# Graph neural network forward pass with neighbour sums and dense layers

A Trainium2 kernel in raw Bass, and a series of changes to it. Each change is traced through the code, then its result is given.

The kernel works on 12,500 nodes held as 98 blocks of 128 rows, with the edges in 1664 tiles of 128. `first_sum` builds a matrix of edge counts for each block in one of three slots `region[:, b, :]`, stores it to `counts_dram` and multiplies it with the three-part features in `H3`; `later_sum` reloads those matrices for the later sums. `check_counts` writes `flag`, and branches on it choose `general_sum`, which gathers and scatter-adds rows tile by tile, where the counts cannot be used. `gcn_dense` and `mlp` handle 14 units of 7 blocks through `stagger`, which interleaves the stages of several units on each engine. Inside a `Block` semaphores counted per block, unit or tile order the engines, and the ends of the `Block`s order one step behind another.

## The inputs

The reference program's inputs, by name, type and shape:

~~~text
x: float32 [12500, 64]
src: int32 [212500]
dst: int32 [212500]
L0_gnn_W_nuc: float32 [32, 128]
L0_gnn_b_nuc: float32 [128]
L0_gnn_W_surf: float32 [32, 128]
L0_gnn_b_surf: float32 [128]
L0_gnn_W_fuse: float32 [256, 64]
L0_gnn_b_fuse: float32 [64]
L1_gnn_WM1: float32 [64, 128]
L1_gnn_bM1: float32 [128]
L1_gnn_WM2: float32 [128, 128]
L1_gnn_bM2: float32 [128]
L1_gnn_WM3: float32 [128, 64]
L1_gnn_bM3: float32 [64]
L1_gnn_WU1: float32 [128, 128]
L1_gnn_bU1: float32 [128]
L1_gnn_WU2: float32 [128, 128]
L1_gnn_bU2: float32 [128]
L1_gnn_WU3: float32 [128, 64]
L1_gnn_bU3: float32 [64]
~~~

## The kernel

This version passes the check below. Parts that the changes do not touch are left out, as marked.

~~~python
from contextlib import ExitStack
import concourse.bass as bass
from concourse import mybir
ALU = mybir.AluOpType
ACT = mybir.ActivationFunctionType
F32 = mybir.dt.float32
F16 = mybir.dt.float16
BF16 = mybir.dt.bfloat16
F8 = mybir.dt.float8e4
I32 = mybir.dt.int32
U32 = mybir.dt.uint32
U8 = mybir.dt.uint8
AX = mybir.AxisListType.X
P = 128
NODES = 12500
EDGES = 212500
F = 64
H = 128
NB = -(-NODES // P)
LAST = NODES - (NB - 1) * P
TILES = 1664
WN = 4
WB = P // WN
NBW = -(-NB // 4) * 4
GROUPS = NBW * WB // P
GC = 5
KEYS = NB * WN
PAD_DST = 16383
SINK = PAD_DST + 1
SUMROWS = SINK + P
MAXDEG = 64.0
SHRINK = 0.97
FAR = float(1 << 22)
MIDDLE = (WN - 1) / 2
UB = 7
UNITS = NB // UB
UN = UB * P
PARTS = 3
EPS = 1e-5
class Chain:
    def __init__(self, eng, sem, base=0):
        self.eng, self.sem, self.base, self.n = eng, sem, base, 0
    def link(self, ins):
        self.n += 1
        ins.then_inc(self.sem, 1)
        self.eng.wait_ge(self.sem, self.base + self.n)
def stagger(eng, stages, count):
    depth = len(stages)
    def step(s, live):
        for k in reversed(range(depth)):
            if stages[k] and k in live:
                stages[k](s - k)
    for s in range(depth - 1):
        step(s, range(0, s + 1))
    with eng.Fori(depth - 1, count) as s:
        step(s, range(depth))
    for s in range(count, count + depth - 1):
        step(s, range(s - count + 1, depth))
def wait_apart(eng, *waits):
    for _, value in waits:
        eng.compute_val(value)
    eng.wait_ge(waits[0][0], 1)
    for sem, value in waits:
        eng.wait_ge(sem, value)
def over(col):
    return col.unsqueeze(2).broadcast_to((P, col.shape[1], F))
def each(row, blocks):
    return row[:, :].unsqueeze(1).broadcast_to((P, blocks, F))
def build(nc, a, out):
    with ExitStack() as ctx:
        def sb(name, shape, dt):
            return ctx.enter_context(nc.sbuf_tensor(name, shape, dt))
        def sem(name):
            return ctx.enter_context(nc.semaphore(name))
        counts_dram = nc.dram_tensor("counts_dram", (NB, P, NB * P), U8).ap()
        feat_dram = nc.dram_tensor("feat_dram", (NB * P, F), F32).ap()
        sum_dram = nc.dram_tensor("sum_dram", (SUMROWS, F), F32).ap()
        X = sb("X", [P, NB, F], F32)
# ... lines 79 to 89 left out
        iota_k = sb("iota_k", [P, KEYS], F16)
        flag = sb("flag", [1, 1], I32)
        w_fuse = sb("w_fuse", [P, 2, F], F32)
        w_gcn = sb("w_gcn", [F, 2 * H], F32)
# ... lines 94 to 106 left out
        def scratch(at, n, dt):
            return flat[:, at:at + 4 * n].bitcast(dt)
        x_blocks = a["x_blocks"].rearrange("(j p) f -> p j f", p=P)
        feat_blocks = feat_dram.rearrange("(j p) f -> p j f", p=P)
        sum_blocks = sum_dram[0:NB * P, :].rearrange("(j p) f -> p j f", p=P)
        dst_i = scratch(0, TILES, I32)
        lo_i = scratch(4 * TILES, TILES, I32)
        iota_i = Hf[:, 0:8, :].bitcast(I32).rearrange("p a b -> p (a b)")
        tri_i = Hf[:, 8:10, :].bitcast(I32).rearrange("p a b -> p (a b)")
# ... lines 116 to 121 left out
        with nc.psum_tensor("ps_deg", [P, 512], F32) as ps_deg, \
                nc.sbuf_tensor("hot_lo", [P, 16, P], BF16) as hot_lo, \
                nc.sbuf_tensor("hot_hi", [P, 16, NBW], BF16) as hot_hi:
# ... lines 125 to 127 left out
            step0 = sem("step0")
            lo_f = scratch(8 * TILES, TILES, F32)
            hi_f = scratch(12 * TILES, TILES, F32)
            loads = [(w_fuse[:, 0, :], a["W_fuse"][0:P, :]), (w_fuse[:, 1, :], a["W_fuse"][P:2 * P, :]),
                     (w_gcn[0:32, 0:H], a["W_nuc"]), (w_gcn[32:64, H:2 * H], a["W_surf"]),
# ... lines 133 to 137 left out
            with nc.Block() as block:
                @block.sync
                def _(sp):
                    sp.dma_start(dst_i, a["dst_grid"]).then_inc(edges_loaded, 16)
                    sp.dma_start(X[:, :, :], x_blocks).then_inc(x_loaded, 16)
                    sp.wait_ge(zeroed, 1)
                    for to, what in loads:
                        sp.dma_start(to, what).then_inc(weights_loaded, 16)
                    for to, name in columns:
                        sp.dma_start(to, a[name].rearrange("(p o) -> p o", o=1)).then_inc(weights_loaded, 16)
                    for to, name in rows:
                        sp.dma_start(to[:, :], a[name].partition_broadcast(P)) \
                            .then_inc(weights_loaded, 16)
                    sp.wait_ge(x_loaded, 16)
                    sp.wait_ge(weights_loaded, 16 * (len(loads) + len(columns) + len(rows)))
                @block.gpsimd
                def _(pool):
                    nc.gpsimd.iota(iota_i[:, 0:KEYS], pattern=[[1, KEYS]], base=0,
                                   channel_multiplier=0).then_inc(iotas_made, 1)
                    nc.gpsimd.iota(tri_i[:, 0:P], pattern=[[1, P]], base=0,
                                   channel_multiplier=-1).then_inc(iotas_made, 1)
                    nc.gpsimd.iota(win_i[:, 0:P], pattern=[[0, P // WB], [-WN, WB]], base=0,
                                   channel_multiplier=1).then_inc(iotas_made, 1)
                    nc.gpsimd.iota(base_i, pattern=[[WN * P, GROUPS]], base=0,
                                   channel_multiplier=WN).then_inc(iotas_made, 1)
                    nc.gpsimd.memset(w_gcn[:, :], 0.0).then_inc(zeroed, 1)
                    nc.gpsimd.memset(ones[:, :], 1.0)
                    nc.gpsimd.memset(H3[:, :, PARTS * F:PARTS * F + 2], 1.0)
                @block.vector
                def _(dve):
# ... lines 168 to 192 left out
                    one_hots(0, True)
                    with dve.Fori(1, TILES // 16) as i:
                        one_hots(i, False)
                @block.tensor
                def _(pe):
                    def count(i, first, last):
                        for g in range(4):
                            pe.wait_ge(hot_made, 4 * i + g + 1)
                            for s in range(4 * g, 4 * g + 4):
                                mm = nc.tensor.matmul(ps_deg[:, 0:NBW], hot_lo[:, s, :], hot_hi[:, s, :],
                                                      start=first and s == 0, stop=last and s == 15,
                                                      skip_group_check=True)
                            mm.then_inc(hot_used, 1)
                    count(0, True, False)
                    with pe.Fori(1, TILES // 16 - 1) as i:
                        count(i, False, False)
                    count(TILES // 16 - 1, False, True)
            with nc.psum_tensor("ps_win", [P, 512], F32) as ps_win, nc.psum_tensor("ps_col", [P, 512], F32) as ps_col, \
                    nc.psum_tensor("ps_key", [P, 2, 2, 512], F32) as ps_key, \
                    nc.sbuf_tensor("colsum", [P, 2, NBW], F32) as colsum, \
                    nc.sbuf_tensor("starts", [P, NBW], F32) as starts, \
                    nc.sbuf_tensor("row_i", [P, 2, GROUPS], I32) as row_i, \
                    nc.sbuf_tensor("row_of", [P, GROUPS], U32) as row_of:
# ... lines 216 to 227 left out
                with nc.Block() as block:
                    @block.tensor
                    def _(pe):
                        pe.wait_ge(deg_ready, 1)
                        nc.tensor.matmul(ps_win[:, 0:NBW], winsel[:, :], deg[:, :], start=True, stop=True)
                        nc.tensor.matmul(ps_col[:, 0:NBW], ones[:, :], deg[:, :], start=True,
                                         stop=True).then_inc(sums_ready, 1)
                        for c in range(GROUPS // GC):
                            pe.wait_ge(codes_made, c + 1)
                            if c >= 2:
                                pe.wait_ge(codes_read, c - 1)
                            for g in range(GC):
                                last = nc.tensor.transpose(
                                    ps_key[:, c % 2, g // 4, g % 4 * P:g % 4 * P + P], code[:, c % 2, g, :], ident[:, :])
                            last.then_inc(turned, 1)
                    @block.gpsimd
                    def _(pool):
                        pool.wait_ge(rows_ready, 1)
                        for c in range(GROUPS // GC):
                            if c >= 2:
                                pool.wait_ge(codes_made, c - 1)
                            for g in range(GC):
                                nc.gpsimd.indirect_dma_start(
                                    out=got[c % 2][:, g, :, :].rearrange("p r e -> p (r e)"), out_offset=None,
                                    in_=a["edge_rows"],
                                    in_offset=bass.IndirectOffsetOnAxis(
                                        ap=row_of[:, GC * c + g:GC * c + g + 1], axis=0)).then_inc(gathered[c], 16)
                    @block.scalar
                    def _(act):
                        act.wait_ge(var_ready, 1)
                        nc.scalar.activation(stat[:, 1, :], stat[:, 0, :], ACT.Sqrt).then_inc(std_ready, 1)
# ... lines 259 to 323 left out
        def scaled_features(tag):
            done = sem("scaled" + tag)
            with nc.Block() as block:
                @block.vector
                def _(dve):
                    nc.vector.tensor_tensor(Hf[:, :, :], X[:, :, :], over(dinv[:, :]),
                                            ALU.mult).then_inc(done, 1)
# ... lines 331 to 336 left out
                def _(act):
                    for k, (lo, up) in enumerate(cuts):
                        nc.scalar.activation(H3[:, lo:up, 0:F], Hf[:, lo:up, :], ACT.Copy).then_inc(hi_made, 1)
                    for k, (lo, up) in enumerate(cuts):
                        act.wait_ge(rest_made, k + 1)
                        nc.scalar.activation(H3[:, lo:up, F:2 * F], rest[:, lo:up, :], ACT.Copy).then_inc(mid_made, 1)
                @block.vector
                def _(dve):
                    for k, (lo, up) in enumerate(cuts):
                        dve.wait_ge(hi_made, k + 1)
                        nc.vector.tensor_tensor(rest[:, lo:up, :], Hf[:, lo:up, :], H3[:, lo:up, 0:F],
                                                ALU.subtract).then_inc(rest_made, 1)
                    for k, (lo, up) in enumerate(cuts):
                        dve.wait_ge(mid_made, k + 1)
                        nc.vector.tensor_tensor(H3[:, lo:up, 2 * F:3 * F], rest[:, lo:up, :], H3[:, lo:up, F:2 * F],
                                                ALU.subtract).then_inc(low_made, 1)
        def first_sum():
            RING, HOTS, LAG = 3, 8, 4
            PAIRS = WB // 2
            DVE_PAIRS = [5, 13]
            ACT_PAIRS = [k for k in range(PAIRS) if k not in DVE_PAIRS]
            with nc.psum_tensor("ps_cnt", [P, 2 * RING, 512], F32) as ps_cnt, \
                    nc.psum_tensor("ps_out", [P, 2, 512], F32) as ps_out, \
                    nc.sbuf_tensor("hot_k", [P, HOTS, KEYS], BF16) as hot_k, \
                    nc.sbuf_tensor("hot_l", [P, HOTS, P], BF16) as hot_l, \
                    nc.sbuf_tensor("win_cols", [P, 2, WB], F32) as win_cols, \
                    nc.sbuf_tensor("part_sum", [P, 3, F], F32) as part_sum:
                cols_copied, hots_made, pairs_made = sem("cols_copied"), sem("hots_made"), sem("pairs_made")
                act_evicted, dve_evicted = sem("act_evicted"), sem("dve_evicted")
                stored = [sem(f"counts_stored{b}") for b in range(3)]
                block_summed, block_taken, block_added = sem("block_summed"), sem("block_taken"), sem("block_added")
                def sums_of(b):
                    return ps_out[:, b % 2, 0:PARTS * F + 1]
# ... lines 370 to 372 left out
                def pair_out(b, k):
                    return counts8[b].rearrange("p h (w d) -> p w h d", d=WN)[:, 2 * k:2 * k + 2, :, :]
                def every_block(eng, body):
                    for b in range(3):
                        body(b, 0, b, b)
                    with eng.Fori(1, NB // 3) as i:
                        for b in range(3):
                            body(3 * i + b, i, b, 3)
                    for b in range(NB % 3):
                        body(NB // 3 * 3 + b, NB // 3, b, 3)
                with nc.Block() as block:
                    @block.sync
                    def _(sp):
                        def store(j, i, b, done):
                            wait_apart(sp, (act_evicted, len(ACT_PAIRS) * (j + 1)),
                                       (dve_evicted, len(DVE_PAIRS) * (j + 1)))
                            sp.dma_start(counts_dram[bass.ds(j, 1), :, :].rearrange("o p n -> (o p) n"),
                                         region[:, b, :]).then_inc(stored[b], 16)
                        every_block(sp, store)
                        for b in range(3):
                            sp.wait_ge(stored[b], 16 * (NB // 3 + (b < NB % 3)))
                    @block.vector
                    def _(dve):
                        def take_block(j, b):
                            dve.wait_ge(block_summed, j + 1)
                            nc.vector.tensor_copy(chk[:, bass.ds(j, 1)], sums_of(b)[:, PARTS * F:PARTS * F + 1])
                            nc.vector.tensor_reduce(part_sum[:, b, :],
# ... lines 400 to 408 left out
                        def make(j, i, b, done):
# ... lines 410 to 415 left out
                            if done == 3:
                                dve.wait_ge(stored[b], 16 * i)
                                dve.wait_ge(block_summed, j - 2)
                            for k in range(WB):
                                s = k % HOTS
# ... lines 421 to 434 left out
                    def _(act):
                        def evict(j, i, b, done):
                            if done == 3:
                                act.wait_ge(stored[b], 16 * i)
                                act.wait_ge(block_summed, j - 2)
                            for k in ACT_PAIRS:
                                wait_apart(act, (pairs_made, PAIRS * j + k + 1))
                                nc.scalar.activation(pair_out(b, k), pair_in(b, k), ACT.Copy,
                                                     scale=SHRINK, saturate=False).then_inc(act_evicted, 1)
                        every_block(act, evict)
                    @block.tensor
                    def _(pe):
# ... lines 447 to 451 left out
                        def sums(j, b, part):
                            for h in part:
                                mm = nc.tensor.matmul(sums_of(b), counts8[b][:, h, :], H3[:, h, 0:PARTS * F + 1],
                                                      start=h == 0, stop=h == NB - 1, skip_group_check=True)
                                if h == NB - 1:
                                    mm.then_inc(block_summed, 1)
                        def start_sums(j, b, done):
                            taken = [(block_taken, j if b == 0 else j - 1)] if done == 3 else []
                            wait_apart(pe, (act_evicted, len(ACT_PAIRS) * (j + 1)),
                                       (dve_evicted, len(DVE_PAIRS) * (j + 1)), *taken)
                        def make(j, i, b, done):
                            for k in range(WB):
# ... lines 464 to 480 left out
        def later_sum(tag, add):
            with nc.psum_tensor("ps_sum" + tag, [P, 3, 512], F32) as ps_sum, \
                    nc.sbuf_tensor("part_sum" + tag, [P, 3, F], F32) as part_sum:
                loaded = [sem(f"counts_loaded{b}{tag}") for b in range(3)]
                block_summed, block_taken, block_added = (sem(n + tag) for n in ("summed", "taken", "added"))
                def every_block(eng, body):
                    for b in range(3):
                        body(b, 0, b, True)
                    with eng.Fori(1, NB // 3) as i:
                        for b in range(3):
                            body(3 * i + b, i, b, False)
                    for b in range(NB % 3):
                        body(NB // 3 * 3 + b, NB // 3, b, False)
                with nc.Block() as block:
                    @block.sync
                    def _(sp):
                        def load(j, i, b, first):
                            if not first:
                                wait_apart(sp, (block_summed, j - 2))
                            sp.dma_start(region[:, b, :], counts_dram[bass.ds(j, 1), :, :]
                                         .rearrange("o p n -> (o p) n")).then_inc(loaded[b], 16)
                        every_block(sp, load)
                    @block.tensor
                    def _(pe):
                        def sums(j, i, b, first):
                            if first:
                                pe.wait_ge(loaded[b], 16)
                            else:
                                wait_apart(pe, (loaded[b], 16 * (i + 1)), (block_taken, j - 2))
                            for h in range(NB):
                                mm = nc.tensor.matmul(ps_sum[:, b, 0:PARTS * F], counts8[b][:, h, :],
                                                      H3[:, h, 0:PARTS * F], start=h == 0, stop=h == NB - 1)
                            mm.then_inc(block_summed, 1)
                        every_block(pe, sums)
                    @block.vector
                    def _(dve):
                        def take(j, i, b, first):
                            dve.wait_ge(block_summed, j + 1)
                            mine = Hf[:, bass.ds(j, 1), :].rearrange("p o f -> p (o f)")
                            parts = ps_sum[:, b, 0:PARTS * F].rearrange("p (t f) -> p f t", f=F)
                            to = part_sum[:, b, :] if add else mine
                            nc.vector.tensor_reduce(to, parts, AX, ALU.add).then_inc(block_taken, 1)
                            if add:
                                dve.wait_ge(block_taken, j + 1)
                                nc.vector.tensor_tensor(mine, mine, part_sum[:, b, :], ALU.add) \
                                    .then_inc(block_added, 1)
                        every_block(dve, take)
        def general_sum(tag, add):
            src_i = scratch(0, TILES, I32)
            dst_i = scratch(4 * TILES, TILES, I32)
            sum_thirds = sum_dram.rearrange("(c p n) f -> c p (n f)", c=3, p=P)
            zero = scratch(8 * TILES, SUMROWS // 3 // P * F, F32)
            with nc.psum_tensor("ps_dst" + tag, [P, 512], F32) as ps_dst, \
                    nc.psum_tensor("ps_rows" + tag, [P, 512], F32) as ps_rows, \
                    nc.sbuf_tensor("rows_in" + tag, [P, F], F32) as rows_in, \
                    nc.sbuf_tensor("rows_out" + tag, [P, F], F32) as rows_out, \
                    nc.sbuf_tensor("diag" + tag, [P, P], F32) as diag, \
                    nc.sbuf_tensor("same" + tag, [P, P], F32) as same, \
                    nc.sbuf_tensor("earlier" + tag, [P, P], F32) as earlier, \
                    nc.sbuf_tensor("cols" + tag, [P, 5], F32) as cols, \
                    nc.sbuf_tensor("src_col" + tag, [P, 1], U32) as src_col, \
                    nc.sbuf_tensor("to_col" + tag, [P, 1], U32) as to_col:
# ... lines 543 to 549 left out
                    def _(sp):
                        sp.dma_start(src_i, a["src_grid"]).then_inc(tables_ready, 16)
                        sp.dma_start(dst_i, a["dst_grid"]).then_inc(tables_ready, 16)
                        sp.dma_start(feat_blocks, Hf[:, :, :]).then_inc(tables_ready, 16)
                        sp.wait_ge(zero_made, 1)
                        for c in range(3):
                            sp.dma_start(sum_thirds[c], zero).then_inc(tables_ready, 16)
                        sp.wait_ge(tables_ready, 16 * 6)
                    @block.vector
                    def _(dve):
                        nc.vector.memset(zero, 0.0).then_inc(zero_made, 1)
                with nc.Block() as block:
                    @block.vector
                    def _(dve):
                        with dve.Fori(0, TILES) as t:
                            chain = Chain(dve, step_g, 6 * t)
                            dve.wait_ge(gathered, 16 * t)
                            dve.wait_ge(scattered, 16 * t)
                            dve.wait_ge(summed, t)
                            nc.vector.tensor_copy(src_col[:, :].bitcast(I32), src_i[:, bass.ds(t, 1)]) \
                                .then_inc(src_ready, 1)
                            chain.link(nc.vector.tensor_copy(cols[:, 0:1], dst_i[:, bass.ds(t, 1)]))
                            nc.vector.tensor_scalar(diag[:, :], ident[:, :], cols[:, 0:1], None,
                                                    ALU.mult).then_inc(diag_ready, 1)
                            dve.wait_ge(dst_spread, t + 1)
                            nc.vector.tensor_scalar(same[:, :], ps_dst[:, 0:P], cols[:, 0:1], None,
                                                    ALU.is_equal).then_inc(same_ready, 1)
                            dve.wait_ge(same_ready, t + 1)
                            chain.link(nc.vector.tensor_tensor(earlier[:, :], same[:, :], before[:, :], ALU.mult))
                            chain.link(nc.vector.tensor_reduce(cols[:, 1:2], earlier[:, :], AX, ALU.max))
                            chain.link(nc.vector.tensor_tensor(cols[:, 2:3], trash[:, :], cols[:, 0:1], ALU.subtract))
                            chain.link(nc.vector.tensor_tensor(cols[:, 3:4], cols[:, 2:3], cols[:, 1:2], ALU.mult))
                            chain.link(nc.vector.tensor_tensor(cols[:, 4:5], cols[:, 3:4], cols[:, 0:1], ALU.add))
                            nc.vector.tensor_copy(to_col[:, :], cols[:, 4:5]).then_inc(to_ready, 1)
                            assert chain.n == 6
                    @block.gpsimd
                    def _(pool):
                        with pool.Fori(0, TILES) as t:
                            wait_apart(pool, (src_ready, t + 1), (summed, t))
                            nc.gpsimd.indirect_dma_start(
                                out=rows_in[:, :], out_offset=None, in_=feat_dram,
                                in_offset=bass.IndirectOffsetOnAxis(ap=src_col[:, :], axis=0)).then_inc(gathered, 16)
                            wait_apart(pool, (rows_ready, t + 1), (to_ready, t + 1), (scattered, 16 * t))
                            nc.gpsimd.indirect_dma_start(
                                out=sum_dram, out_offset=bass.IndirectOffsetOnAxis(ap=to_col[:, :], axis=0),
                                in_=rows_out[:, :], in_offset=None, compute_op=ALU.add).then_inc(scattered, 16)
                        pool.wait_ge(scattered, 16 * TILES)
                    @block.tensor
                    def _(pe):
                        with pe.Fori(0, TILES) as t:
                            pe.wait_ge(diag_ready, t + 1)
                            nc.tensor.matmul(ps_dst[:, 0:P], ones[:, :], diag[:, :], start=True,
                                             stop=True).then_inc(dst_spread, 1)
                            pe.wait_ge(same_ready, t + 1)
                            pe.wait_ge(gathered, 16 * (t + 1))
                            pe.wait_ge(rows_ready, t)
                            nc.tensor.matmul(ps_rows[:, 0:F], same[:, :], rows_in[:, :], start=True,
                                             stop=True).then_inc(summed, 1)
                    @block.scalar
                    def _(act):
                        with act.Fori(0, TILES) as t:
                            act.wait_ge(summed, t + 1)
                            act.wait_ge(scattered, 16 * t)
                            nc.scalar.activation(rows_out[:, :], ps_rows[:, 0:F], ACT.Copy).then_inc(rows_ready, 1)
                fetched, totalled = sem("fetched" + tag), sem("totalled" + tag)
                got = region[:, 0:2, :].rearrange("p a b -> p (a b)").bitcast(F32).rearrange("p (j f) -> p j f", f=F)
                with nc.Block() as block:
                    @block.sync
                    def _(sp):
                        sp.dma_start(got if add else Hf[:, :, :], sum_blocks).then_inc(fetched, 16)
                        sp.wait_ge(fetched, 16)
                    @block.vector
                    def _(dve):
                        if add:
                            dve.wait_ge(fetched, 16)
                            nc.vector.tensor_tensor(Hf[:, :, :], Hf[:, :, :], got, ALU.add).then_inc(totalled, 1)
        def check_counts():
            worst, spread = sem("worst"), sem("spread")
            step_c, total = sem("step_c"), sem("total")
            with nc.sbuf_tensor("off", [P, NB], F32) as off, nc.sbuf_tensor("bad", [P, 4], F32) as bad, \
                    nc.sbuf_tensor("bads", [1, 2], F32) as bads, nc.psum_tensor("ps_bad", [P, 512], F32) as ps_bad:
                with nc.Block() as block:
                    @block.vector
                    def _(dve):
                        chain = Chain(dve, step_c)
                        chain.link(nc.vector.tensor_tensor(off[:, :], chk[:, :], deg[:, 0:NB], ALU.not_equal))
                        chain.link(nc.vector.tensor_reduce(bad[:, 0:1], off[:, :], AX, ALU.max))
                        chain.link(nc.vector.tensor_reduce(bad[:, 1:2], deg[:, 0:NB], AX, ALU.max))
                        chain.link(nc.vector.tensor_scalar(bad[:, 2:3], bad[:, 1:2], MAXDEG, None, ALU.is_gt))
                        nc.vector.tensor_tensor(bad[:, 3:4], bad[:, 0:1], bad[:, 2:3], ALU.max).then_inc(worst, 1)
                        dve.wait_ge(spread, 1)
                        chain.link(nc.vector.tensor_reduce(bads[:, 0:1], ps_bad[0:1, 0:P], AX, ALU.max))
                        nc.vector.tensor_copy(flag[:, :], bads[:, 0:1]).then_inc(total, 1)
                        dve.wait_ge(total, 1)
                    @block.tensor
                    def _(pe):
                        pe.wait_ge(worst, 1)
                        nc.tensor.transpose(ps_bad[0:1, 0:P], bad[:, 3:4], ident[:, :]).then_inc(spread, 1)
        def gcn_dense():
            with nc.psum_tensor("ps_t", [P, 2, 512], F32) as ps_t, \
                    nc.psum_tensor("ps_h", [P, 2, 2, 512], F32) as ps_h, \
                    nc.psum_tensor("ps_f", [P, 512], F32) as ps_f, \
                    nc.sbuf_tensor("agg", [P, UB, F], F32) as agg, nc.sbuf_tensor("agg_t", [F, UN], F32) as agg_t, \
                    nc.sbuf_tensor("neg", [P, 2, UN], F32) as neg, nc.sbuf_tensor("lin", [P, 2, UN], F32) as lin, \
                    nc.sbuf_tensor("hid", [P, 2, UN], F32) as hid:
                scaled, turned, copied, hidden = sem("d_scaled"), sem("d_turned"), sem("d_copied"), sem("d_hidden")
                neg_made, exp_made, lin_made = sem("neg_made"), sem("exp_made"), sem("lin_made")
                elu_made, fused, out_made = sem("elu_made"), sem("fused"), sem("fused_out")
                halves = ((0, 512), (512, UN))
                with nc.Block() as block:
                    @block.vector
                    def _(dve):
# ... lines 662 to 677 left out
                        def leave(u):
                            dve.wait_ge(fused, u + 1)
                            nc.vector.tensor_tensor(Hf[:, bass.ds(UB * u, UB), :],
                                                    ps_f[:, 0:UB * F].rearrange("p (j f) -> p j f", f=F),
                                                    over(dinv[:, bass.ds(UB * u, UB)]),
                                                    ALU.mult).then_inc(out_made, 1)
                        stagger(dve, [scale, elu, leave], UNITS)
                    @block.tensor
                    def _(pe):
                        def turn(u):
                            wait_apart(pe, (scaled, u + 1), (copied, u))
                            for k in range(UB):
                                mm = nc.tensor.transpose(ps_t[0:F, k // 4, k % 4 * P:k % 4 * P + P], agg[:, k, :],
                                                         ident[:, :])
                            mm.then_inc(turned, 1)
                        def hide(u):
                            pe.wait_ge(copied, u + 1)
                            for m in range(2):
                                pe.wait_ge(lin_made, 2 * u)
# ... lines 697 to 700 left out
                        def fuse(u):
                            pe.wait_ge(elu_made, 2 * u + 2)
                            pe.wait_ge(out_made, u)
                            for k in range(UB):
                                for m in range(2):
# ... lines 706 to 710 left out
                    def _(act):
                        def copy(u):
                            act.wait_ge(turned, u + 1)
                            act.wait_ge(hidden, 2 * u)
                            nc.scalar.activation(agg_t[:, :], ps_t[0:F, :, :].rearrange("p a b -> p (a b)")[:, 0:UN],
                                                 ACT.Copy).then_inc(copied, 1)
                        def elu(u):
                            for m in range(2):
# ... lines 719 to 728 left out
        def softmax_residual():
            exped, shifted, added, normed, step_s = (sem(n) for n in ("exped", "shifted", "added", "normed", "step_s"))
            with nc.Block() as block:
# ... lines 732 to 748 left out
                def _(act):
                    for k, (lo, up) in enumerate(cuts):
                        act.wait_ge(shifted, k + 1)
                        nc.scalar.activation(Hf[:, lo:up, :], Hf[:, lo:up, :], ACT.Exp).then_inc(exped, 1)
                @block.gpsimd
                def _(pool):
                    for k, (lo, up) in enumerate(cuts):
                        pool.wait_ge(normed, k + 1)
                        nc.gpsimd.tensor_tensor(X[:, lo:up, :], X[:, lo:up, :], Hf[:, lo:up, :],
                                                ALU.add).then_inc(added, 1)
# ... lines 759 to 785 left out
                def _(act):
                    for k, (lo, up) in enumerate(cuts):
                        act.wait_ge(centred, k + 1)
                        nc.scalar.activation(square[:, lo:up, :], X[:, lo:up, :], ACT.Square).then_inc(squared, 1)
                    act.wait_ge(var_made, 1)
                    nc.scalar.activation(stat[:, 2, :], stat[:, 1, :], ACT.Sqrt).then_inc(std_made, 1)
# ... lines 792 to 794 left out
                    def _(sp):
                        for k, (lo, up) in enumerate(cuts):
                            sp.wait_ge(finished, k + 1)
                            up = min(up, NB - 1)
                            sp.dma_start(full[:, lo:up, :], X[:, lo:up, :]).then_inc(stored, 16)
                        sp.dma_start(out[(NB - 1) * P:NODES, :], X[0:LAST, NB - 1, :]).then_inc(stored, 16)
                        sp.wait_ge(stored, 16 * (len(cuts) + 1))
        def mlp(tag, width, w1, w2, w3, hb, b3, residual):
            with nc.psum_tensor("ps_t" + tag, [P, 2, 512], F32) as ps_t, \
                    nc.psum_tensor("ps_1" + tag, [P, 2, 512], F32) as ps_1, \
                    nc.psum_tensor("ps_2" + tag, [P, 2, 512], F32) as ps_2, \
                    nc.psum_tensor("ps_3" + tag, [P, 512], F32) as ps_3, \
                    nc.sbuf_tensor("into" + tag, [P, UB, width], F32) as into, \
                    nc.sbuf_tensor("into_t" + tag, [width, UN], F32) as into_t, \
                    nc.sbuf_tensor("hid_1" + tag, [P, UN], F32) as hid_1, \
                    nc.sbuf_tensor("hid_2" + tag, [P, UN], F32) as hid_2, \
                    nc.sbuf_tensor("res" + tag, [P, UB, F], F32) as res:
                taken, turned, copied = (sem(n + tag) for n in ("m_taken", "m_turned", "m_copied"))
                one, one_act, two, two_act = (sem(n + tag) for n in ("m_one", "m_one_act", "m_two", "m_two_act"))
                three, biased, out_made = (sem(n + tag) for n in ("m_three", "m_biased", "m_out"))
                halves = ((0, 512), (512, UN))
                def layer(ps, w, src):
# ... lines 817 to 819 left out
                def whole(ps, rows=P):
                    return ps[0:rows, :, :].rearrange("p a b -> p (a b)")[:, 0:UN]
                with nc.Block() as block:
                    @block.gpsimd
                    def _(pool):
                        def take(u):
                            pool.wait_ge(turned, u)
                            if width == 2 * F:
                                nc.gpsimd.tensor_copy(into[:, :, F:2 * F], Hf[:, bass.ds(UB * u, UB), :])
                            nc.gpsimd.tensor_copy(into[:, :, 0:F], X[:, bass.ds(UB * u, UB), :]).then_inc(taken, 1)
                        stagger(pool, [take, None, None, None], UNITS)
                    @block.tensor
                    def _(pe):
                        def turn(u):
                            wait_apart(pe, (taken, u + 1), (copied, u))
                            for k in range(UB):
                                mm = nc.tensor.transpose(ps_t[0:width, k // 4, k % 4 * P:k % 4 * P + P],
                                                         into[:, k, :], ident[:, :])
                            mm.then_inc(turned, 1)
                        def first(u):
                            pe.wait_ge(copied, u + 1)
                            pe.wait_ge(one_act, u)
                            layer(ps_1, w1, into_t).then_inc(one, 1)
                        def second(u):
                            pe.wait_ge(one_act, u + 1)
                            pe.wait_ge(two_act, u)
                            layer(ps_2, w2, hid_1).then_inc(two, 1)
                        def third(u):
                            pe.wait_ge(two_act, u + 1)
# ... lines 849 to 855 left out
                    def _(act):
                        def copy(u):
                            act.wait_ge(turned, u + 1)
                            act.wait_ge(one, u)
                            nc.scalar.activation(into_t[:, :], whole(ps_t, width), ACT.Copy).then_inc(copied, 1)
                        def relu(u):
                            act.wait_ge(one, u + 1)
                            act.wait_ge(two, u)
                            nc.scalar.activation(hid_1[:, :], whole(ps_1), ACT.Relu,
                                                 bias=b_hid[:, hb:hb + 1]).then_inc(one_act, 1)
                        stagger(act, [copy, relu, None, None], UNITS)
                    @block.vector
                    def _(dve):
                        def relu(u):
                            dve.wait_ge(two, u + 1)
                            dve.wait_ge(three, u)
                            nc.vector.tensor_scalar(hid_2[:, :], whole(ps_2), b_hid[:, hb + 1:hb + 2], 0.0, ALU.add,
                                                    ALU.max).then_inc(two_act, 1)
                        def leave(u):
                            dve.wait_ge(three, u + 1)
                            if residual:
                                dve.wait_ge(out_made, u)
                            mine = (X if residual else Hf)[:, bass.ds(UB * u, UB), :]
                            to = res[:, :, :] if residual else mine
                            nc.vector.tensor_tensor(to, ps_3[:, 0:UB * F].rearrange("p (j f) -> p j f", f=F),
                                                    each(b3, UB), ALU.add).then_inc(biased, 1)
                            if residual:
                                dve.wait_ge(biased, u + 1)
                                nc.vector.tensor_tensor(mine, mine, res[:, :, :], ALU.add).then_inc(out_made, 1)
                        stagger(dve, [None, None, relu, leave], UNITS)
        scaled_features("")
        three_parts("_1")
        first_sum()
        check_counts()
        general = nc.alloc_registers("general")
        nc.regs_load(general, flag[0:1, 0:1])
        with nc.If_ne(general, 0):
            nc.all_engine_barrier()
            scaled_features("_g")
            general_sum("_g1", True)
        gcn_dense()
        with nc.If_ne(general, 0):
            nc.all_engine_barrier()
            general_sum("_g2", True)
        with nc.Else():
            nc.all_engine_barrier()
            three_parts("_2")
            later_sum("_2", True)
        softmax_residual()
        layer_norm("_1", False)
        mlp("_m", F, wm1, wm2, wm3, 0, b_m3, False)
        with nc.If_ne(general, 0):
            nc.all_engine_barrier()
            general_sum("_g3", False)
        with nc.Else():
            nc.all_engine_barrier()
            three_parts("_3")
            later_sum("_3", False)
        mlp("_u", 2 * F, wu1, wu2, wu3, 2, b_u3, True)
        layer_norm("_2", True)
WEIGHTS = ["L0_gnn_W_nuc", "L0_gnn_b_nuc", "L0_gnn_W_surf", "L0_gnn_b_surf", "L0_gnn_W_fuse", "L0_gnn_b_fuse",
           "L1_gnn_WM1", "L1_gnn_bM1", "L1_gnn_WM2", "L1_gnn_bM2", "L1_gnn_WM3", "L1_gnn_bM3",
           "L1_gnn_WU1", "L1_gnn_bU1", "L1_gnn_WU2", "L1_gnn_bU2", "L1_gnn_WU3", "L1_gnn_bU3"]
def kernel(**inputs):
    import numpy as np
    import concourse.bacc as bacc
    from concourse.bass_utils import run_bass_kernel_spmd
    x, src, dst = (np.asarray(inputs[n]) for n in ("x", "src", "dst"))
    edges = TILES * P
    src_pad = np.zeros(edges + P, src.dtype)
    dst_pad = np.full(edges + P, PAD_DST, dst.dtype)
# ... lines 927 to 930 left out
    arrays = {
        "x_blocks": x_blocks,
        "src_grid": np.ascontiguousarray(src_pad[:edges].reshape(P, TILES)),
        "dst_grid": np.ascontiguousarray(dst_pad[:edges].reshape(P, TILES)),
        "edge_rows": np.ascontiguousarray(np.concatenate([rows[:-1], rows[1:]], axis=1).reshape(TILES, 4 * P)),
    }
    for name in WEIGHTS:
        arrays[name.split("gnn_")[1]] = np.ascontiguousarray(inputs[name])
    nc = bacc.Bacc("TRN2", target_bir_lowering=False, num_devices=1)
    aps = {n: nc.dram_tensor(n + "_in", v.shape, mybir.dt.from_np(v.dtype), kind="ExternalInput").ap()
           for n, v in arrays.items()}
    out = nc.dram_tensor("out_dram", (NODES, F), F32, kind="ExternalOutput").ap()
# ... lines 943 to 946 left out
~~~

## The check

Each version is built for the chip and then run in the instruction-level simulator with its race detector on. The run must end, and the outputs must be finite and agree with the reference within bounds. A version can fail by a data race (a PSUM bank conflict among them), a semaphore race, a deadlock, NaN or inf, wrong values, a read of memory that it has not written, or a refusal by the build. The simulator fills memory that was never written with NaN and refuses most reads of bytes that still belong to an earlier tile.

## Change 1, to the kernel above

~~~diff
--- before.py
+++ after.py
@@ -890,25 +890,20 @@
         general = nc.alloc_registers("general")
         nc.regs_load(general, flag[0:1, 0:1])
         with nc.If_ne(general, 0):
-            nc.all_engine_barrier()
             scaled_features("_g")
             general_sum("_g1", True)
         gcn_dense()
         with nc.If_ne(general, 0):
-            nc.all_engine_barrier()
             general_sum("_g2", True)
         with nc.Else():
-            nc.all_engine_barrier()
             three_parts("_2")
             later_sum("_2", True)
         softmax_residual()
         layer_norm("_1", False)
         mlp("_m", F, wm1, wm2, wm3, 0, b_m3, False)
         with nc.If_ne(general, 0):
-            nc.all_engine_barrier()
             general_sum("_g3", False)
         with nc.Else():
-            nc.all_engine_barrier()
             three_parts("_3")
             later_sum("_3", False)
         mlp("_u", 2 * F, wu1, wu2, wu3, 2, b_u3, True)
~~~

The change removes the all_engine_barrier calls that open each If_ne and Else arm, leaving the branches and their contents as they were. Two things are to be checked: whether each arm's first accesses to Hf and region come after every engine's accesses in the block before the branch, and whether every engine loads general from flag after check_counts has written it.

`check_counts`, the block before the first branch, touches `chk`, `deg`, `off`, `bad`, `bads`, `ps_bad`, `ident` and `flag`, not `Hf`. Before the second and third branches VectorE's `leave` writes `Hf`, and the arms then read it from SP or ScalarE. A `Block`'s end lies between, and the kernel already relies on it alone: `later_sum`'s matmuls read `H3`, written by `three_parts`, after waits on `loaded` and `block_taken` only. For `region`, `first_sum`'s stores are waited out at 16 * 33, 16 * 33 and 16 * 32, and `later_sum`'s loads are each waited for by TensorE. The arms start behind finished accesses.

`flag` is written by `nc.vector.tensor_copy(flag[:, :], bads[:, 0:1]).then_inc(total, 1)`, and `dve.wait_ge(total, 1)` ends that body. An increment attached to an engine instruction fires on its completion, as the Trainium skill's page "PSUM — Partial Sum Buffer" says, so VectorE leaves the `Block` with the value landed. `nc.regs_load` stands after that `Block`. The removed barriers stood inside the arms, behind the load and the branch test, so they never ordered it.

Verdict: it passes the check.

Result: the version passed the check.

## Change 2, to the kernel above

~~~diff
--- before.py
+++ after.py
@@ -57,8 +57,7 @@
     for s in range(count, count + depth - 1):
         step(s, range(s - count + 1, depth))
 def wait_apart(eng, *waits):
-    for _, value in waits:
-        eng.compute_val(value)
+    waits = [(sem, value if isinstance(value, int) else eng.snap(value)) for sem, value in waits]
     eng.wait_ge(waits[0][0], 1)
     for sem, value in waits:
         eng.wait_ge(sem, value)
@@ -496,7 +495,7 @@
                     def _(sp):
                         def load(j, i, b, first):
                             if not first:
-                                wait_apart(sp, (block_summed, j - 2))
+                                sp.wait_ge(block_summed, j - 2)
                             sp.dma_start(region[:, b, :], counts_dram[bass.ds(j, 1), :, :]
                                          .rearrange("o p n -> (o p) n")).then_inc(loaded[b], 16)
                         every_block(sp, load)
~~~

The change makes wait_apart snap its non-integer values in place of calling compute_val, and gives later_sum's load a plain wait on block_summed. Two things are to be checked: whether the values snapped across the unrolled loop bodies of first_sum fit each engine's registers, and whether the wait for j - 2 keeps each load into region[:, b, :] behind the matmuls that read that slot's previous block.

`wait_apart` makes one value per pair that is not a Python integer, and its last reader is `eng.wait_ge(sem, value)` in the same call. In `first_sum` ScalarE calls it for the 14 entries of `ACT_PAIRS` in each of three blocks, 42 calls in a loop body, with one pair each. SP's `store` has two pairs and TensorE's `start_sums` three. No value outlives its call, so at most three are live together in these calls, and a register is free again for the next call. The snap stands inside the loop body, so each trip takes its own j.

In `later_sum` the loads that wait have j of 3 or more, so j - 2 is at least 1 and the dropped wait for 1 is implied. Block j uses slot j mod 3, last read by block j - 3. TensorE adds 1 to `block_summed` on the last of a block's 98 matmuls. Matmuls complete in program order, as the Trainium skill's page "TensorE: Matmul & The Clock Gate" states, so a count of j - 2 means blocks 0 to j - 3 are finished. The slot is free when its load is issued.

Verdict: it passes the check.

Result: the version passed the check.

## Change 3, to the kernel above

~~~diff
--- before.py
+++ after.py
@@ -50,9 +50,9 @@
         for k in reversed(range(depth)):
             if stages[k] and k in live:
                 stages[k](s - k)
-    for s in range(depth - 1):
+    for s in range(depth):
         step(s, range(0, s + 1))
-    with eng.Fori(depth - 1, count) as s:
+    with eng.Fori(depth, count) as s:
         step(s, range(depth))
     for s in range(count, count + depth - 1):
         step(s, range(s - count + 1, depth))
~~~

The change peels one more step out of stagger's loop, so that the prologue covers s from 0 to depth - 1 and the Fori starts at depth. Two things are to be checked: whether every stage still runs once, in order, for each unit from 0 to count - 1, and whether the last stage's waits and slices are right when unit 0 arrives as a Python integer.

`count` is `UNITS`, 98 // 7 = 14, and `depth` is 3 in `gcn_dense` and 4 in `mlp`. At the peeled step s = depth - 1, `range(0, s + 1)` is the whole `range(depth)`, the set that the loop's first trip used. Stage k now runs units 0 to depth - 1 - k in the prologue, depth - k to 13 - k in the loop, and 14 - k to 13 in the epilogue. Each unit occurs once, in ascending order, and within a step the stages still run in reverse. The loop keeps 11 or 10 trips. Every engine's sequence of stage calls is the old one, so every wait meets the same increments.

The last stage now gets unit 0 as an integer. In `mlp`, leave(0) waits for `three` at 1 and, where `residual` holds, for `out_made` at 0, which passes at once; its slice is `bass.ds(0, 7)`. `gcn_dense`'s leave(0) waits for `fused` at 1 and uses the same slice. Integer units already reach the last stage in the epilogue, for example units 11 to 13 with depth 4. The waits and slices hold.

Verdict: it passes the check.

Result: the version passed the check.

## Change 4, on top of change 3

~~~diff
--- before.py
+++ after.py
@@ -561,7 +561,7 @@
                 with nc.Block() as block:
                     @block.vector
                     def _(dve):
-                        with dve.Fori(0, TILES) as t:
+                        def tile(t):
                             chain = Chain(dve, step_g, 6 * t)
                             dve.wait_ge(gathered, 16 * t)
                             dve.wait_ge(scattered, 16 * t)
@@ -582,9 +582,12 @@
                             chain.link(nc.vector.tensor_tensor(cols[:, 4:5], cols[:, 3:4], cols[:, 0:1], ALU.add))
                             nc.vector.tensor_copy(to_col[:, :], cols[:, 4:5]).then_inc(to_ready, 1)
                             assert chain.n == 6
+                        tile(0)
+                        with dve.Fori(1, TILES) as t:
+                            tile(t)
                     @block.gpsimd
                     def _(pool):
-                        with pool.Fori(0, TILES) as t:
+                        def tile(t):
                             wait_apart(pool, (src_ready, t + 1), (summed, t))
                             nc.gpsimd.indirect_dma_start(
                                 out=rows_in[:, :], out_offset=None, in_=feat_dram,
@@ -593,10 +596,13 @@
                             nc.gpsimd.indirect_dma_start(
                                 out=sum_dram, out_offset=bass.IndirectOffsetOnAxis(ap=to_col[:, :], axis=0),
                                 in_=rows_out[:, :], in_offset=None, compute_op=ALU.add).then_inc(scattered, 16)
+                        tile(0)
+                        with pool.Fori(1, TILES) as t:
+                            tile(t)
                         pool.wait_ge(scattered, 16 * TILES)
                     @block.tensor
                     def _(pe):
-                        with pe.Fori(0, TILES) as t:
+                        def tile(t):
                             pe.wait_ge(diag_ready, t + 1)
                             nc.tensor.matmul(ps_dst[:, 0:P], ones[:, :], diag[:, :], start=True,
                                              stop=True).then_inc(dst_spread, 1)
@@ -605,12 +611,18 @@
                             pe.wait_ge(rows_ready, t)
                             nc.tensor.matmul(ps_rows[:, 0:F], same[:, :], rows_in[:, :], start=True,
                                              stop=True).then_inc(summed, 1)
+                        tile(0)
+                        with pe.Fori(1, TILES) as t:
+                            tile(t)
                     @block.scalar
                     def _(act):
-                        with act.Fori(0, TILES) as t:
+                        def tile(t):
                             act.wait_ge(summed, t + 1)
                             act.wait_ge(scattered, 16 * t)
                             nc.scalar.activation(rows_out[:, :], ps_rows[:, 0:F], ACT.Copy).then_inc(rows_ready, 1)
+                        tile(0)
+                        with act.Fori(1, TILES) as t:
+                            tile(t)
                 fetched, totalled = sem("fetched" + tag), sem("totalled" + tag)
                 got = region[:, 0:2, :].rearrange("p a b -> p (a b)").bitcast(F32).rearrange("p (j f) -> p j f", f=F)
                 with nc.Block() as block:
~~~

The change turns the four per-tile loop bodies of general_sum into functions, calls each for tile 0, and loops over tiles 1 to TILES - 1. Two things are to be checked: whether the Chain base of 6 * t on step_g matches the increments already made when the loop begins, and whether the peeled tile 0 makes the same waits and increments on all four engines.

One call of the vector `tile` makes six links: the copy into `cols[:, 0:1]`, the product into `earlier`, the reduction, and the three steps into `cols[:, 2:3]`, `cols[:, 3:4]` and `cols[:, 4:5]`. tile(0) has base 0 and leaves `step_g` at 6. The loop starts at t = 1 with base 6 * 1 = 6, so its first link waits for 7, the value that its own increment gives. `assert chain.n == 6` keeps the step.

In tile 0 VectorE waits for `gathered`, `scattered` and `summed` at 0 and sets `src_ready` and `diag_ready` to 1. TensorE answers with `dst_spread`, and VectorE sets `same_ready` and `to_ready`. Pool gathers after `src_ready` at 1, TensorE's second matmul follows `gathered` at 16, ScalarE follows `summed` at 1, and Pool scatters after `rows_ready` and `to_ready` at 1. These are the old trip's waits with t = 0.

Each engine then makes 1663 trips, 1664 tiles in all. `scattered` ends at 16 * 1664, which `pool.wait_ge(scattered, 16 * TILES)` asks for. The tiles run complete and in order.

Verdict: it passes the check.

Result: the version passed the check.
